# Two attention and feed-forward layers over sixteen sequences of 512 tokens

A Trainium2 kernel in raw Bass, and a series of changes to it. Each change is traced through the code, then its result is given.

Each engine traces its own `body` generator, over 64 slots on the compute engines, for `Body` objects numbered from -2 up, so one body works on stages of several batches at once; the second layer starts while the first ends. Scores are computed twice: into `s1`, from which the vector engine reduces row maxima into `maxs`, and into `st`, where two rows at `MROW` apply the maximum inside the matmul before the scalar engine's exponential writes `probs`. The maxima reach those rows as a high and a low part in `msp`, by way of a transpose, `mT` and two DMAs into `qs`. One PSUM bank, `work`, serves most other products and is passed around by `work_full` and `work_taken`. Explicit semaphores, most of them per layer with counts from `B.count`, `B.packs` and `B.use`, give the ordering between the engines.

## The inputs

The reference program's inputs, by name, type and shape:

~~~text
L0_attn_x: float32 [16, 512, 128]
L0_attn_W_DQ: float32 [64, 8]
L0_attn_W_UQ: float32 [8, 64]
L0_attn_W_DKV: float32 [128, 8]
L0_attn_W_UKV: float32 [16, 128]
L0_attn_W_QR: float32 [64, 8]
L0_attn_W_KR: float32 [64, 8]
L0_attn_W_O: float32 [8, 8]
L0_attn_q_norm_w: float32 [8]
L0_attn_k_norm_w: float32 [8]
L0_ffn_W_r: float32 [128, 128]
L0_ffn_W_k: float32 [128, 128]
L0_ffn_W_v: float32 [128, 128]
L0_ffn_mu_r: float32 [128]
L0_ffn_mu_k: float32 [128]
L1_attn_w_qkv: float32 [128, 384]
L1_attn_w_proj: float32 [128, 128]
L1_attn_b_proj: float32 [128]
L1_ffn_fc1_A: float32 [32, 128, 64]
L1_ffn_fc1_B: float32 [32, 64, 512]
L1_ffn_fc2_A: float32 [32, 512, 64]
L1_ffn_fc2_B: float32 [32, 64, 128]
L1_ffn_fc1_logits: float32 [32]
L1_ffn_fc2_logits: float32 [32]
~~~

## The kernel

This version passes the check below. Parts that the changes do not touch are left out, as marked.

~~~python
import collections
import math
from contextlib import ExitStack
from itertools import zip_longest
import numpy as np
import concourse.bass as bass
from concourse import mybir
F32 = mybir.dt.float32
BF16 = mybir.dt.bfloat16
I32 = mybir.dt.int32
U16 = mybir.dt.uint16
ALU = mybir.AluOpType
ACT = mybir.ActivationFunctionType
AX_X = mybir.AxisListType.X
P = 128
NB, T, D = 16, 512, 128
H, HD = 16, 8
NT = T // P
G = 4
NG = H // G
FF = 512
NF = FF // P
PRIM, RANK = 32, 64
NC = PRIM * RANK // P
VW = 32
SCALE = float(HD) ** -0.5
LN_EPS = 1e-5
RMS_EPS = 1.1920929e-07
NEG = -1e30
TWO_ONES = 1.0 + 0x3F80 / 2.0 ** 23
PHI = (1.0 + math.sqrt(5.0)) / 2.0
GELU_C, GELU_K = 0.7978845608028654, 0.044715
Q_PARTS = (0, 0, 1, 0, 1, 2)
K_PARTS = (0, 1, 0, 2, 1, 0)
TERMS = len(Q_PARTS)
BROW = 48
BIAS_ROWS = 4 * 3
MROW = BROW + BIAS_ROWS
KROWS = MROW + 2
E, HALF = 2, P // 2
STACK_DMAS = 2 * E * TERMS
MROW_DMAS = 2
FIRST, LAST = -2, NB
COMPOSE_FROM = 24
ST_BANKS, MAX_BANKS = 2, 4
PACKS = {
    0: (((0, 0),), ((2, 0), (2, 2)), ((0, 1),), ((1, 0), (3, 0)), ((0, 2),), ((1, 1), (3, 1)), ((0, 3),),
        ((2, 1), (2, 3)), ((1, 2), (3, 2)), ((1, 3), (3, 3))),
    1: tuple(((kt, j),) for kt in range(NT) for j in (1, 0, 3, 2)),
}
TILES = [[(p, pack, tile) for p, pack in enumerate(PACKS[layer]) for tile in pack] for layer in range(2)]
PACK_ROWS = len(PACKS[0])
EXPS = [len(PACKS[layer]) for layer in range(2)]
def beside_tiles(layer):
    seen, order = collections.Counter(), []
    for _, _, (kt, j) in TILES[layer]:
        e, qt = 1 - j % E, NT - 1 - kt
        order.append((e + E * seen[e, qt], qt))
        seen[e, qt] += 1
    return order
BESIDE = [beside_tiles(layer) for layer in range(2)]
def max_blocks(i):
    _, pack, tile = TILES[0][i]
    qt = BESIDE[0][i][1]
    if qt == 1:
        column, diagonal = 2 * P * pack.index(tile), (P, 3 * P)
    elif qt == NT - 1:
        column, diagonal = 0, (3 * P,)
    else:
        column, diagonal = (0 if qt == 2 else 3 * P), (2 * P, 3 * P)
    return column, (diagonal if tile == pack[-1] else None)
def max_column(j, qt):
    return 2 * NT * (j % E) + NT * (j // E) + qt
def place(layer, kt, j):
    if layer == 1:
        return G * kt + j, 0, T
    width = T - P * kt
    row, column = {0: (j, 0), 1: (G + j, 0), 3: (G + j, T - P), 2: (2 * G + j % 2, 2 * P * (j // 2))}[kt]
    return row, column, width
WORK_USES = {
# ... lines 81 to 89 left out
OTHER_WORK = {
# ... lines 91 to 94 left out
USES = [sorted(((n, use[2]) for n, use in WORK_USES[layer].items()), key=lambda n: WORK_USES[layer][n[0]][0])
        for layer in range(2)]
def bf16_parts(x):
    parts, left = [], np.asarray(x, np.float64)
    for _ in range(3):
        bits = left.astype(np.float32).view(np.uint32)
        bits = ((bits + 0x7FFF + ((bits >> 16) & 1)) >> 16).astype(np.uint32)
        parts.append(bits.astype(np.uint16))
        left = left - (bits << 16).view(np.float32).astype(np.float64)
    return parts
# ... lines 105 to 111 left out
    def sign_bits(x):
        return np.where(x > 0, 0x3F80, np.where(x < 0, 0xBF80, 0)).astype(np.uint16)
# ... lines 114 to 122 left out
class Body:
    def __init__(self, layer, number, i=None):
        self.layer, self.number, self.i = layer, number, i
        self.beside = None
    def has(self, off):
        return 0 <= self.number + off < NB
    def parity(self, off):
        return (self.number + off) % 2
    def due(self, name, slot):
        at = {**WORK_USES[self.layer], **OTHER_WORK[self.layer]}[name]
        return at[0] == slot and self.has(at[-1])
    def out(self, name, slot, more=0):
        at, later, off = WORK_USES[self.layer][name]
        return at + later + more == slot and self.has(off)
    def after(self, name, slot, later):
        at, off = OTHER_WORK[self.layer][name]
        return at + later == slot and self.has(off)
    def count(self, per, extra=0, off=0):
        fixed = per * (self.number + off) + extra
        return fixed if self.i is None else self.i * (2 * per) + fixed
    def packs(self, layer, u, number, off=0):
        return EXPS[layer] * (NG * (self.number + off) + u) + number
    def use(self, name):
        table = USES[self.layer]
        before = sum(1 for n in range(FIRST, self.number) for _, off in table if 0 <= n + off < NB)
        for n, off in table:
            if n == name:
                break
            before += self.has(off)
        return before if self.i is None else self.i * (2 * len(table)) + before
    def other_layers_uses(self, name):
        other = self.beside
        slot = WORK_USES[self.layer][name][0] + (other.layer == 0)
        table = USES[other.layer]
        before = sum(1 for n in range(FIRST, other.number) for _, off in table if 0 <= n + off < NB)
        return before + sum(1 for n, off in table if WORK_USES[other.layer][n][0] < slot and other.has(off))
def run(body):
    for _ in body:
        pass
def run_first_layer(eng, body):
    for n in range(FIRST + 2, LAST - 1):
        run(body(Body(0, n)))
def run_both_layers(body, n):
    old, new = Body(0, LAST - 1 + n), Body(1, FIRST + n)
    old.beside, new.beside = new, old
    for _ in zip_longest(body(old), body(new)):
        pass
def run_second_layer(eng, body):
    for n in range(FIRST + 2, LAST + 1):
        run(body(Body(1, n)))
def wait(eng, sem, value):
    if not isinstance(value, int) or value > 0:
        eng.wait_ge(sem, value)
def wait_apart(eng, sem, value, passed):
    if not isinstance(value, int):
        eng.wait_ge(sem, value)
        eng.sem_inc(passed, 1)
    elif value > 0:
        eng.wait_ge(sem, value)
def build(nc, a, out):
    x_in = a["L0_attn_x"]
    x1_dram = nc.dram_tensor("x1_between_layers", (NB, T, D), F32).ap()
    parts_dram = nc.dram_tensor("parts_scratch", (2, 3, P, T), BF16).ap()
# ... lines 186 to 193 left out
    with ExitStack() as ctx:
        def sb(name, shape, dt=F32):
            return ctx.enter_context(nc.sbuf_tensor(name, shape, dt))
        def sem(name):
            return ctx.enter_context(nc.semaphore(name))
        s1 = ctx.enter_context(nc.psum_tensor("scores_for_max", [P, MAX_BANKS, T], F32))
        st = ctx.enter_context(nc.psum_tensor("scores_transposed", [P, ST_BANKS, T], F32))
        acc = ctx.enter_context(nc.psum_tensor("pv_acc", [P, T], F32))
        work = ctx.enter_context(nc.psum_tensor("work", [P, T], F32))
# ... lines 203 to 271 left out
        S = []
        for layer in range(2):
            S.append({n: sem(f"{n}_{layer}") for n in (
                "x_loaded", "res_loaded", "parts_stored", "stack_loaded", "mrow_loaded", "x_stored",
                "work_full", "work_taken",
                "st_ready", "s1_ready", "pv_done",
                "exp_done", "acc_taken", "sq_done", "tanh_done", "part0_done", "part1_done", "root_done",
                "vals_done",
                "red_done", "msplit", "ln", "xn_done", "mix_done", "rms", "rest_done",
                "beside_done", "rec", "gelu", "hidden_done",
                "part2_done", "post",
                "pow_ln", "kact_done", "masked", "emul_pool", "k_done", "slots_moved")})
        block = ctx.enter_context(nc.Block())
        ENGINES = 5
        SETUP_LOADS, LATER_LOADS = 18, 10
        def border(eng, n):
            eng.drain().then_inc(ready, 1)
            eng.wait_ge(ready, ENGINES * n)
        stage_b1 = probs[:, 0:NC].rearrange("p a n -> p (a n)")
# ... lines 291 to 293 left out
        def load_for_compose(eng, n):
            stage, name = compose_loads[n]
            eng.dma_start(stage.rearrange("p (c n) -> p c n", c=NC),
                          a[name].rearrange("(c p) n -> p c n", p=P)).then_inc(compose_in[n], 16)
        @block.sync
        def _(sp):
# ... lines 300 to 321 left out
            def body(B):
                s, layer = S[B.layer], B.layer
                def load_stack(side):
                    wait_apart(sp, s["parts_stored"], B.count(32, 32, 1), passed)
                    wait_apart(sp, s["st_ready"], B.count(NG * EXPS[layer], 0), passed)
                    dst = (qs, ks)[side][B.parity(1)]
                    for t, part in enumerate((Q_PARTS, K_PARTS)[side]):
                        heads = parts_dram[side, part].rearrange("(h e d) n -> e d h n", e=E, d=HD)
                        for e in range(E):
                            row = HALF * e + HD * t
                            sp.dma_start(dst[row:row + HD, :, :], heads[e]).then_inc(s["stack_loaded"], 16)
                def load_x(off):
                    wait_apart(sp, s["xn_done"], B.count(NT, 0, off), passed)
                    sp.dma_start(x_tile[:], x_src[layer][B.count(1, off)].rearrange("(t p) f -> p t f", p=P)
                                 ).then_inc(s["x_loaded"], 16)
                for u in range(NG):
                    if u == 0 and B.number == FIRST:
                        load_x(2)
                    off = (u + 1) // NG
                    nu = (u + 1) % NG
                    if B.has(off):
                        wait_apart(sp, s["work_taken"], B.use(f"MT{u}") + 1, passed)
                        for part in range(2):
                            sp.dma_start(
                                qs[B.parity(off)][MROW + part::HALF, G // E * nu:G // E * nu + G // E, :]
                                .rearrange("e j (x n) -> e (j x) n", n=P),
                                mT[2 * NT * E * part:2 * NT * E * (part + 1), :]).then_inc(s["mrow_loaded"], 16)
                    if u == 0 and B.has(-1):
                        if layer == 0:
                            wait(sp, s["post"], B.count(2, 0, -1))
                        elif B.has(-2):
                            sp.wait_ge(s["work_taken"], Body(1, B.number - 1).use("PR") + 1)
                        sp.dma_start(x_res[:], x_src[layer][B.count(1, -1)].rearrange("(t p) f -> p t f", p=P)
                                     ).then_inc(s["res_loaded"], 16)
                    if u < 2 and B.has(1) and (layer == 1 or u == 0):
                        load_stack(u)
                        if layer == 0:
                            load_stack(1)
                    if u == 2 and B.has(3):
                        load_x(3)
                    if u == 3 and B.has(2):
                        wait_apart(sp, s["stack_loaded"], B.count(16 * STACK_DMAS, 0, 2), passed)
                        for side in range(2):
                            wait_apart(sp, s["part2_done"], B.count(2, side + 1, 2), passed)
                            sp.dma_start(parts_dram[side].rearrange("a f n -> f a n"), parts[:, side]
                                         ).then_inc(s["parts_stored"], 16)
                    yield
# ... lines 369 to 377 left out
            run(first)
            sp.wait_ge(setup_pool, 5)
            run(body(Body(0, FIRST + 1)))
            run_first_layer(sp, body)
            old = S[0]
            sp.wait_ge(old["xn_done"], NT * NB)
            sp.wait_ge(old["x_stored"], 16 * NT * (LAST - 2))
            sp.wait_ge(old["stack_loaded"], 16 * STACK_DMAS * NB)
# ... lines 386 to 401 left out
        def _(pe):
# ... lines 403 to 414 left out
            def compose_first(slot):
                c = (slot - COMPOSE_FROM) // 2
                if slot < COMPOSE_FROM or slot % 2 or c >= NC:
                    return
                if c == 0:
                    pe.wait_ge(setup_dve, 6)
                    pe.wait_ge(compose_in[1], 16)
                last = mm(st[:, 0, :], stage_a1[:, P * c:P * c + P], stage_b1[:, FF * c:FF * c + FF],
                          start=(c == 0), stop=(c == NC - 1))
                if c == NC - 1:
                    last.then_inc(setup_pe, 1)
            def compose_second(slot):
                f, c = slot // NC, slot % NC
                if slot == 0:
                    pe.wait_ge(setup_dve, 7)
                    pe.wait_ge(compose_in[2], 16)
                last = mm(st[:, 1, P * f:P * f + P], stage_a2[:, FF * c + P * f:FF * c + P * f + P],
                          stage_b2[:, P * c:P * c + P], start=(c == 0), stop=(c == NC - 1))
                if slot == NF * NC - 1:
                    last.then_inc(setup_pe, 1)
            def body(B):
                s, layer = S[B.layer], B.layer
                def claim(name):
                    wait(pe, s["work_taken"], B.use(name))
                    if B.beside:
                        wait(pe, S[B.beside.layer]["work_taken"], B.other_layers_uses(name))
                def taken_out(name):
                    pe.wait_ge(s["work_taken"], B.use(name) + 1)
# ... lines 443 to 507 left out
                def other(slot):
# ... lines 509 to 517 left out
                    if B.due(f"MT{u}", slot):
                        claim(f"MT{u}")
                        pe.wait_ge(s["msplit"], B.count(2 * NG, 2 * mu_ + 2, mo))
                        tr(work[0:2 * G * NT, 0:P // 2].bitcast(BF16), msp[:].rearrange("p a b -> p (a b)"),
                           identb[:]).then_inc(full, 1)
                    if B.due("XT", slot):
                        claim("XT")
                        pe.wait_ge(s["xn_done"], B.count(NT, NT, 2))
                        for t in range(NT):
                            last = tr(work[:, P * t:P * t + P], xn[:, t, :], ident[:])
                        last.then_inc(full, 1)
                    if layer == 0:
# ... lines 530 to 534 left out
                        if B.due("FV", slot):
                            claim("FV")
                            pe.wait_ge(s["kact_done"], B.count(1, 1, 1))
                            mm(work[:], wrkv[:, 2, :], fd[:], start=True, stop=True).then_inc(full, 1)
                        for t in range(NT):
                            if B.due(f"PJ{t}", slot):
# ... lines 541 to 561 left out
                    else:
# ... lines 563 to 582 left out
                            for t in range(NT):
                                last = mm(work[:, P * t:P * t + P],
                                          xnT[:, B.parity(1), 1 + P * t:1 + P * t + P], wqkv[:, 2 * P:3 * P],
                                          start=True, stop=True)
                            last.then_inc(full, 1)
                        for t in range(NT):
                            if B.out("Y", slot, t - WORK_USES[1]["Y"][1]):
                                if t == 0:
                                    claim("Y")
                                    pe.wait_ge(s["hidden_done"], B.count(NF, NF, 1))
                                for f in range(NF):
                                    last = mm(work[:, P * t:P * t + P], big[:, f, P * t:P * t + P], w2[:, f, :],
                                              start=(f == 0), stop=(f == NF - 1))
                                if t == NT - 1:
                                    last.then_inc(full, 1)
                        for side, name in enumerate(("QT", "KT")):
                            if B.due(name, slot):
                                claim(name)
                                if side == 0:
# ... lines 602 to 625 left out
            run_both_layers(body, 0)
            pe.wait_ge(S[0]["red_done"], NG * EXPS[0] * NB)
            run_both_layers(body, 1)
            border(pe, 1)
# ... lines 630 to 632 left out
        def _(act):
# ... lines 634 to 640 left out
            def body(B):
                s, layer = S[B.layer], B.layer
                full, taken = s["work_full"], s["work_taken"]
                def filled(name):
                    act.wait_ge(full, B.use(name) + 1)
                def other(slot):
                    u = slot // 16
                    mo, mu_ = (u + 1) // NG, (u + 1) % NG
                    if B.out(f"MT{u}", slot):
                        filled(f"MT{u}")
                        wait(act, s["mrow_loaded"], B.count(NG * 16 * MROW_DMAS, 16 * MROW_DMAS * mu_, mo))
                        fn(mT[:], work[0:2 * G * NT, 0:P // 2].bitcast(BF16), ACT.Copy).then_inc(taken, 1)
                    if B.out("XT", slot):
                        filled("XT")
                        fn(xnT[:, B.parity(2), 1:T + 1], work[:], ACT.Copy).then_inc(taken, 1)
                    for side, name in enumerate(("QT", "KT")):
                        if B.out(name, slot):
# ... lines 658 to 660 left out
                    if layer == 0:
                        if B.out("FR", slot):
                            filled("FR")
                            fn(fc[:], work[:], ACT.Tanh, scale=0.5).then_inc(taken, 1)
                        if B.out("FK", slot):
                            filled("FK")
                            fn(fd[:], work[:], ACT.Relu).then_inc(taken, 1)
                        for t in range(NT):
                            if B.out(f"PJ{t}", slot):
                                filled(f"PJ{t}")
                                if t == 0:
                                    wait(act, s["vals_done"], B.count(1, 0, 2))
                                fn(big[:, t, :], work[:], ACT.Copy).then_inc(taken, 1)
                        if B.due("VALUES", slot):
                            wait(act, s["pv_done"], B.count(NG * NT, 0))
                            fn(vals[:, B.parity(1), :, :, 0:HD],
                               big[:, :, 3 * P:4 * P].rearrange("p t (h d) -> p t h d", h=H), ACT.Copy
                               ).then_inc(s["vals_done"], 1)
                        if B.out("FT", slot):
# ... lines 680 to 682 left out
                            fn(ffn[:, B.parity(1)].rearrange("p t d -> p (t d)"), work[:], ACT.Copy, scale=0.5
                               ).then_inc(taken, 1)
                        if B.due("SQUARE", slot):
                            act.wait_ge(taken, B.use("PJ3") + 1)
                            fn(sqr[:], big[:, :, 0:2 * P], ACT.Square).then_inc(s["sq_done"], 1)
                        if B.due("ROOT", slot):
                            act.wait_ge(s["rms"], B.count(4, 3, 2))
                            fn(rrms[:], ssq[:], ACT.Sqrt).then_inc(s["root_done"], 1)
                    else:
                        for f in range(NF):
                            if B.out(f"H{f}", slot):
                                filled(f"H{f}")
                                wait(act, s["hidden_done"], B.count(NF, f, 1))
                                fn(fd[:], work[:], ACT.Copy)
                                fn(fa[:], work[:], ACT.Square, scale=GELU_K ** 0.5).then_inc(taken, 1)
                            if B.out(f"H{f}", slot, 2):
                                act.wait_ge(s["gelu"], B.count(NF, f + 1, 1))
# ... lines 700 to 714 left out
                def first_part(side):
                    filled(("QT", "KT")[side])
                    wait(act, s["parts_stored"], B.count(32, 0, 2))
                    fn(parts[:, side, 0, :], work[:], ACT.Copy).then_inc(s["part0_done"], 1)
                def second_part(side):
                    act.wait_ge(taken, B.use(("QT", "KT")[side]) + 1)
                    fn(parts[:, side, 1, :], rest[:, side], ACT.Copy).then_inc(s["part1_done"], 1)
                for u in range(NG):
                    for kt in range(NT):
                        for j in range(G):
                            number, pack, tile = TILES[layer][4 * kt + j]
                            if B.has(0) and tile == pack[-1]:
                                if layer == 0 and number == 0:
                                    wait(act, s["pv_done"], B.count(NG * NT, NT * (u - 1)))
                                if layer == 1 and j == 0:
                                    wait(act, s["pv_done"], B.count(NG * NT, NT * (u - 1) + kt + 1))
                                act.wait_ge(s["st_ready"], B.count(NG * EXPS[layer], EXPS[layer] * u + number + 1))
                                row = place(layer, *tile)[0] + (PACK_ROWS * (u % 2) if layer == 0 else 0)
# ... lines 733 to 742 left out
            run(body(Body(0, FIRST)))
            act.wait_ge(setup_pool, 5)
            run(body(Body(0, FIRST + 1)))
            act.wait_ge(stage_free, 3)
# ... lines 747 to 755 left out
        def _(dve):
            v = nc.vector
            def weigh(l):
                dve.wait_ge(compose_in[3 * l], 16)
                rows = (stage_a1, stage_b2)[l].rearrange("p (c n) -> p c n", c=NC)
                v.tensor_tensor(rows, rows, lcol[:, l, :].unsqueeze(2).broadcast_to([P, NC, P]),
                                ALU.mult).then_inc(setup_dve, 1)
            def set_up():
                dve.wait_ge(setup_in, 16 * SETUP_LOADS)
# ... lines 765 to 792 left out
                v.tensor_tensor(wcat[:], s1[:, 0, :].rearrange("p (a n) -> p a n", a=4),
                                blocks[:].unsqueeze(1).broadcast_to([P, 4, P]), ALU.mult)
                v.tensor_tensor(normw[:, 1, :], normw[:, 0, :], normw[:, 1, :], ALU.mult).then_inc(rep_chain, 1)
                dve.wait_ge(rep_chain, 4)
                other_map = wcat[:, 2, :].rearrange("p (h d) -> p h d", h=H)
# ... lines 798 to 800 left out
            def before_second_body():
                weigh(1)
                dve.wait_ge(later_in, 16 * LATER_LOADS)
                v.tensor_scalar(mu[:, 2:4], mu[:, 0:2], -1.0, 1.0, ALU.mult, ALU.add).then_inc(rep_chain, 1)
                dve.wait_ge(rep_chain, 5)
            def after_second_body():
                dve.wait_ge(setup_pe, 3)
                v.tensor_copy(w1[:], st[:, 0, :]).then_inc(stage_free, 1)
                dve.wait_ge(setup_pe, 4)
                v.tensor_scalar(w2[:].rearrange("p f d -> p (f d)"), st[:, 1, :], 0.5, None, ALU.mult
                                ).then_inc(stage_free, 1)
                v.memset(vals[:, 1], 0.0).then_inc(rep_chain, 1)
                dve.wait_ge(rep_chain, 6)
                v.memset(vals[:, 1, :, :, HD:HD + 1].rearrange("p t h d -> p (t h) d"), 1.0
                         ).then_inc(stage_free, 1)
            def body(B):
                s, layer = S[B.layer], B.layer
                full, taken = s["work_full"], s["work_taken"]
                def filled(name):
                    dve.wait_ge(full, B.use(name) + 1)
                def taken_out(name):
                    dve.wait_ge(taken, B.use(name) + 1)
                def link(op, name, per, n, off):
                    op.then_inc(s[name], 1)
                    dve.wait_ge(s[name], B.count(per, n, off))
                def first(u, kt):
                    mo, mu_ = (u + 1) // NG, (u + 1) % NG
                    if kt == 0 and B.has(mo):
                        m = maxs[:, mu_ % 2, :]
                        dve.wait_ge(s["red_done"], B.packs(layer, mu_ + 1, 0, mo))
                        link(v.tensor_scalar(msp[:, 0, :], m, -1.0, None, ALU.mult),
                             "msplit", 2 * NG, 2 * mu_ + 1, mo)
                        v.scalar_tensor_tensor(out=msp[:, 1, :], in0=m, scalar=-1.0, in1=msp[:, 0, :],
                                               op0=ALU.mult, op1=ALU.subtract).then_inc(s["msplit"], 1)
                def other(slot):
                    u = slot // 16
                    oo, ou = (-1, u + 2) if u < 2 else (0, u - 2)
                    if B.out(f"OT{u}", slot):
                        filled(f"OT{u}")
                        heads = work[:].rearrange("p (t j c) -> p t j c", t=NT, j=G)
                        link(v.reciprocal(rsum[:], heads[:, :, :, HD]), "rec", NG, ou + 1, oo)
                        if ou == 0 and layer == 0 and B.has(oo - 1):
                            dve.wait_ge(s["post"], B.count(2, 2, oo - 1))
                        v.tensor_tensor(
                            att[:, :, G * HD * ou:G * HD * (ou + 1)].rearrange("p t (j d) -> p t j d", j=G),
                            heads[:, :, :, 0:HD], rsum[:].unsqueeze(3).broadcast_to([P, NT, G, HD]),
                            ALU.mult).then_inc(taken, 1)
                    if B.due("LN", slot):
                        dve.wait_ge(s["x_loaded"], B.count(16, 16, 2))
                        for t in range(NT):
                            last = v.bn_stats(stats[:, t, :], x_tile[:, t, :])
                        last.then_inc(s["ln"], 1)
                        wait_apart(dve, s["ln"], B.count(3, 1, 2), passed)
                        for t in range(NT):
                            last = v.bn_aggr(mv[:, t, :], stats[:, t, :])
                        link(last, "ln", 3, 2, 2)
                        v.tensor_scalar(mv[:, :, 1], mv[:, :, 1], LN_EPS, None, ALU.add).then_inc(s["ln"], 1)
                    if B.due("NORM", slot):
                        dve.wait_ge(s["pow_ln"], B.count(1, 1, 2))
                        for t in range(NT):
                            v.tensor_scalar(xn[:, t, :], x_tile[:, t, :], mv[:, t, 0:1], rstd[:, t:t + 1],
                                            ALU.subtract, ALU.mult).then_inc(s["xn_done"], 1)
                    for side, name in enumerate(("QT", "KT")):
                        if B.out(name, slot, 1):
                            leave_rest(side)
                    if layer == 0:
                        if B.due("MIX", slot):
                            xt = xnT[:, B.parity(1), :]
                            for n, mix in enumerate((fa, fb)):
                                link(v.tensor_scalar(mix[:], xt[:, 1:T + 1], mu[:, n:n + 1], None, ALU.mult),
                                     "mix_done", 4, 2 * n + 1, 1)
# ... lines 872 to 874 left out
                        if B.out("FV", slot):
                            filled("FV")
                            v.scalar_tensor_tensor(out=fa[:], in0=fc[:], scalar=1.0, in1=work[:],
                                                   op0=ALU.add, op1=ALU.mult).then_inc(taken, 1)
                        if B.due("MEAN", slot):
                            dve.wait_ge(s["sq_done"], B.count(1, 1, 2))
# ... lines 881 to 892 left out
                    else:
# ... lines 894 to 898 left out
                        if B.out("PR", slot):
                            filled("PR")
                            dve.wait_ge(s["beside_done"], B.count(2, 2, -1))
                            wait(dve, s["x_stored"], B.count(16 * NT, 0, -1))
                            v.tensor_tensor(x_new[:].rearrange("p t d -> p (t d)"), work[:],
                                            x_res[:].rearrange("p t d -> p (t d)"), ALU.add).then_inc(taken, 1)
                def leave_rest(side):
                    filled(("QT", "KT")[side])
                    dve.wait_ge(s["part0_done"], B.count(2, side + 1, 2))
                    v.tensor_tensor(rest[:, side], work[:], parts[:, side, 0, :], ALU.subtract).then_inc(taken, 1)
                def gelu_inner(f):
                    taken_out(f"H{f}")
                    v.scalar_tensor_tensor(out=fb[:], in0=fa[:], scalar=1.0, in1=fd[:], op0=ALU.add,
                                           op1=ALU.mult).then_inc(s["gelu"], 1)
                def gelu_outer(f):
                    dve.wait_ge(s["tanh_done"], B.count(NF, f + 1, 1))
                    v.scalar_tensor_tensor(out=big[:, f, :], in0=fc[:], scalar=1.0, in1=fd[:],
                                           op0=ALU.add, op1=ALU.mult).then_inc(s["hidden_done"], 1)
                for u in range(NG):
                    for kt in range(NT):
                        first(u, kt)
                        so, su = (0, u + 2) if u < 2 else (1, u - 2)
                        for j in range(NT):
                            m = NT * kt + j
                            number, pack, tile = TILES[layer][m]
                            if B.has(so) and layer == 0 and tile == pack[-1]:
                                dve.wait_ge(s["s1_ready"], B.packs(0, su, number + 1, so))
                                bank = s1[:, B.packs(0, su, number, so) % MAX_BANKS, :]
                                jh, qt = BESIDE[0][m]
                                column = max_column(jh, qt)
                                if qt == 1:
                                    v.reduce_max(maxs[:, su % 2, column - NT:column + 1:NT],
                                                 bank.rearrange("p (b n) -> p b n", b=2), AX_X
                                                 ).then_inc(s["red_done"], 1)
                                elif qt == 0:
                                    wide = max_column(jh, 2)
                                    v.reduce_max(maxs[:, su % 2, wide:wide + 1], bank[:, 0:3 * P], AX_X)
                                    v.reduce_max(maxs[:, su % 2, column:column + 1], bank[:, 3 * P:T], AX_X
                                                 ).then_inc(s["red_done"], 1)
                                else:
                                    v.reduce_max(maxs[:, su % 2, column:column + 1], bank, AX_X
                                                 ).then_inc(s["red_done"], 1)
                            if B.has(so) and layer == 1 and j % 2 == 1:
                                dve.wait_ge(s["s1_ready"], B.packs(1, su, m + 1, so))
                                column = max_column(*BESIDE[1][m - 1])
                                bank = (B.packs(1, su, m, so) - 1) % MAX_BANKS
                                v.reduce_max(maxs[:, su % 2, :].rearrange("p (e x) -> p e x", e=E)[:, :, column],
                                             s1[:, bank:bank + 2, :], AX_X).then_inc(s["red_done"], 2)
                            other(16 * u + 4 * kt + j)
                            yield
            for slot, _ in enumerate(body(Body(0, FIRST))):
                if slot == OTHER_WORK[0]["NORM"][0]:
                    set_up()
            before_second_body()
            run(body(Body(0, FIRST + 1)))
            after_second_body()
            run_first_layer(dve, body)
# ... lines 956 to 962 left out
        @block.gpsimd
        def _(pool):
            g = nc.gpsimd
            g.memset(half[:], -0.5).then_inc(setup_pool, 1)
            pool.wait_ge(setup_pool, 1)
            g.memset(a_batch[:], T)
            def clear_first_buffers():
                g.memset(vals[:, 0], 0.0).then_inc(setup_pool, 1)
                g.memset(stacks[:, :, 0, :].bitcast(F32), 0.0).then_inc(setup_pool, 1)
                g.memset(stacks[:, :, 1, :].bitcast(F32), TWO_ONES).then_inc(setup_pool, 1)
                pool.wait_ge(setup_pool, 4)
                g.memset(vals[:, 0, :, :, HD:HD + 1].rearrange("p t h d -> p (t h) d"), 1.0).then_inc(setup_pool, 1)
                pool.wait_ge(setup_pool, 5)
            def body(B):
                s, layer = S[B.layer], B.layer
                def third_part(side):
                    pool.wait_ge(s["part1_done"], B.count(2, side + 1, 2))
                    g.tensor_tensor(parts[:, side, 2, :], rest[:, side], parts[:, side, 1, :],
                                    ALU.subtract).then_inc(s["part2_done"], 1)
                def store():
                    first = B.i is None and B.number == 1
                    if not first:
                        wait(pool, s["x_stored"], B.count(16 * NT, 0, -1))
                        g.tensor_tensor(slots_now[:, layer, :], slots_now[:, layer, :], a_batch[:], ALU.add
                                        ).then_inc(s["slots_moved"], 1)
                        wait_apart(pool, s["slots_moved"], B.count(1, 0, -1), passed)
                    if layer == 0:
                        pool.wait_ge(s["post"], B.count(2, 2, -1))
                    else:
                        pool.wait_ge(s["work_taken"], B.use("PR") + 1)
                    for t in range(NT):
                        g.indirect_dma_start(x_dst[layer],
                                             bass.IndirectOffsetOnAxis(slots_now[:, layer, t:t + 1], 0),
                                             x_new[:, t, :], None).then_inc(s["x_stored"], 16)
                def other(slot):
                    if B.due("STORE", slot):
                        store()
                    if B.after("LN", slot, 1):
                        pool.wait_ge(s["ln"], B.count(3, 3, 2))
                        g.tensor_tensor(rstd[:], mv[:, :, 1], half[:, 0:NT], ALU.pow).then_inc(s["pow_ln"], 1)
                    if layer == 0:
                        if B.out("FK", slot, 1):
                            pool.wait_ge(s["work_taken"], B.use("FK") + 1)
                            g.tensor_tensor(fd[:], fd[:], fd[:], ALU.mult).then_inc(s["kact_done"], 1)
                        if B.due("POST", slot):
                            pool.wait_ge(s["work_taken"], B.use("OT1") + 1)
                            pool.wait_ge(s["res_loaded"], B.count(16, 16, -1))
                            wait(pool, s["x_stored"], B.count(16 * NT, 0, -1))
                            g.tensor_tensor(x_new[:], x_res[:], att[:], ALU.add).then_inc(s["post"], 1)
                            pool.wait_ge(s["post"], B.count(2, 1, -1))
                            g.tensor_tensor(x_new[:], x_new[:], ffn[:, B.parity(-1)], ALU.add
                                            ).then_inc(s["post"], 1)
                        if B.after("SCALE_QK", slot, 1):
                            pool.wait_ge(s["rms"], B.count(4, 4, 2))
                            k = big[:, :, P:2 * P]
                            kh = k.rearrange("p t (h d) -> p t h d", h=H)
                            g.tensor_tensor(kh, kh, normw[:, 1, :].unsqueeze(1).unsqueeze(1)
                                            .broadcast_to([P, NT, H, HD]), ALU.mult).then_inc(s["k_done"], 1)
                            pool.wait_ge(s["k_done"], B.count(2, 1, 2))
                            g.tensor_tensor(k, k, big[:, :, 2 * P:3 * P], ALU.add).then_inc(s["k_done"], 1)
                    else:
                        if B.due("BESIDE", slot):
                            pool.wait_ge(s["res_loaded"], B.count(16, 16, -1))
                            g.tensor_tensor(x_res[:], x_res[:], ffn[:, B.parity(-1)], ALU.add
                                            ).then_inc(s["beside_done"], 1)
                            pool.wait_ge(s["beside_done"], B.count(2, 1, -1))
                            g.tensor_tensor(x_res[:], x_res[:], bproj[:].unsqueeze(1).broadcast_to([P, NT, D]),
                                            ALU.add).then_inc(s["beside_done"], 1)
                    for side, name in enumerate(("QT", "KT")):
                        if B.out(name, slot, 3):
                            third_part(side)
                def mask(off, u, kt):
                    exps = max(n for n, pack in enumerate(PACKS[0]) if (kt, G - 1) in pack) + 1
                    wait_apart(pool, s["exp_done"], B.count(NG * EXPS[0], EXPS[0] * u + exps, off), passed)
                    row, column, width = place(0, kt, 0)
                    row += PACK_ROWS * (u % 2)
                    if kt == 2:
                        diag = probs[:, row:row + G // 2, :].rearrange("p a (b n) -> p (a b) n", n=width)[:, :, 0:P]
                    else:
                        diag = probs[:, row:row + G, column:column + P]
                    g.affine_select(out=diag, in_=diag, compare_op=ALU.is_ge, fill=0.0, base=0,
                                    pattern=[[0, G], [1, P]], channel_multiplier=-1).then_inc(s["masked"], 1)
                for u in range(NG):
                    for kt in range(NT):
                        if layer == 0:
                            mo, mu_ = (-1, NG - 1) if u == 0 else (0, u - 1)
                            if kt < NT - 1 and B.has(mo):
                                mask(mo, mu_, kt + 1)
                            if kt == NT - 1 and B.has(0):
                                mask(0, u, 0)
                        if B.has(0) and layer == 1:
                            pool.wait_ge(s["exp_done"], B.count(64, 16 * u + 4 * kt + 4))
                            diag = probs[:, G * kt:G * kt + G, P * kt:P * kt + P]
                            g.tensor_tensor(diag, diag, near_bias[:, kt, :].unsqueeze(1).broadcast_to([P, G, P]),
                                            ALU.mult).then_inc(s["emul_pool"], 1)
                        for j in range(G):
                            other(16 * u + 4 * kt + j)
# ... lines 1060 to 1063 left out
            run(body(Body(0, FIRST + 1)))
            pool.wait_ge(later_in, 16 * LATER_LOADS)
            run_first_layer(pool, body)
            run_both_layers(body, 0)
# ... lines 1068 to 1071 left out
def kernel(**inputs):
# ... lines 1073 to 1100 left out
    for name, value in send.items():
        value = _np.ascontiguousarray(value)
        arrays[f"in_{name}_dram"] = value
        args[name] = nc.dram_tensor(f"in_{name}_dram", value.shape, _mybir.dt.from_np(value.dtype),
                                    kind="ExternalInput").ap()
    out = nc.dram_tensor("out_0_dram", (NB, T, D), _mybir.dt.float32, kind="ExternalOutput").ap()
# ... lines 1107 to 1110 left out
~~~

## The check

Each version is built for the chip and then run in the instruction-level simulator with its race detector on. The run must end, and the outputs must be finite and agree with the reference within bounds. A version can fail by a data race (a PSUM bank conflict among them), a semaphore race, a deadlock, NaN or inf, wrong values, a read of memory that it has not written, or a refusal by the build. The simulator fills memory that was never written with NaN and refuses most reads of bytes that still belong to an earlier tile.

## Change 1, to the kernel above

~~~diff
--- before.py
+++ after.py
@@ -27,7 +27,7 @@
 LN_EPS = 1e-5
 RMS_EPS = 1.1920929e-07
 NEG = -1e30
-TWO_ONES = 1.0 + 0x3F80 / 2.0 ** 23
+TWO_MINUS_ONES = -(1.0 + 0xBF80 / 2.0 ** 23)
 PHI = (1.0 + math.sqrt(5.0)) / 2.0
 GELU_C, GELU_K = 0.7978845608028654, 0.044715
 Q_PARTS = (0, 0, 1, 0, 1, 2)
@@ -42,7 +42,7 @@
 MROW_DMAS = 2
 FIRST, LAST = -2, NB
 COMPOSE_FROM = 24
-ST_BANKS, MAX_BANKS = 2, 4
+ST_BANKS, MAX_BANKS = 3, 3
 PACKS = {
     0: (((0, 0),), ((2, 0), (2, 2)), ((0, 1),), ((1, 0), (3, 0)), ((0, 2),), ((1, 1), (3, 1)), ((0, 3),),
         ((2, 1), (2, 3)), ((1, 2), (3, 2)), ((1, 3), (3, 3))),
@@ -823,15 +823,6 @@
                 def link(op, name, per, n, off):
                     op.then_inc(s[name], 1)
                     dve.wait_ge(s[name], B.count(per, n, off))
-                def first(u, kt):
-                    mo, mu_ = (u + 1) // NG, (u + 1) % NG
-                    if kt == 0 and B.has(mo):
-                        m = maxs[:, mu_ % 2, :]
-                        dve.wait_ge(s["red_done"], B.packs(layer, mu_ + 1, 0, mo))
-                        link(v.tensor_scalar(msp[:, 0, :], m, -1.0, None, ALU.mult),
-                             "msplit", 2 * NG, 2 * mu_ + 1, mo)
-                        v.scalar_tensor_tensor(out=msp[:, 1, :], in0=m, scalar=-1.0, in1=msp[:, 0, :],
-                                               op0=ALU.mult, op1=ALU.subtract).then_inc(s["msplit"], 1)
                 def other(slot):
                     u = slot // 16
                     oo, ou = (-1, u + 2) if u < 2 else (0, u - 2)
@@ -916,11 +907,12 @@
                                            op0=ALU.add, op1=ALU.mult).then_inc(s["hidden_done"], 1)
                 for u in range(NG):
                     for kt in range(NT):
-                        first(u, kt)
                         so, su = (0, u + 2) if u < 2 else (1, u - 2)
                         for j in range(NT):
                             m = NT * kt + j
                             number, pack, tile = TILES[layer][m]
+                            if B.has(so) and m == 0:
+                                wait(dve, s["msplit"], B.count(2 * NG, 2 * (su - 1), so))
                             if B.has(so) and layer == 0 and tile == pack[-1]:
                                 dve.wait_ge(s["s1_ready"], B.packs(0, su, number + 1, so))
                                 bank = s1[:, B.packs(0, su, number, so) % MAX_BANKS, :]
@@ -938,12 +930,12 @@
                                 else:
                                     v.reduce_max(maxs[:, su % 2, column:column + 1], bank, AX_X
                                                  ).then_inc(s["red_done"], 1)
-                            if B.has(so) and layer == 1 and j % 2 == 1:
+                            if B.has(so) and layer == 1:
                                 dve.wait_ge(s["s1_ready"], B.packs(1, su, m + 1, so))
-                                column = max_column(*BESIDE[1][m - 1])
-                                bank = (B.packs(1, su, m, so) - 1) % MAX_BANKS
-                                v.reduce_max(maxs[:, su % 2, :].rearrange("p (e x) -> p e x", e=E)[:, :, column],
-                                             s1[:, bank:bank + 2, :], AX_X).then_inc(s["red_done"], 2)
+                                column = max_column(*BESIDE[1][m])
+                                v.reduce_max(maxs[:, su % 2, column:column + 1],
+                                             s1[:, B.packs(1, su, m, so) % MAX_BANKS, :], AX_X
+                                             ).then_inc(s["red_done"], 1)
                             other(16 * u + 4 * kt + j)
                             yield
             for slot, _ in enumerate(body(Body(0, FIRST))):
@@ -969,7 +961,7 @@
             def clear_first_buffers():
                 g.memset(vals[:, 0], 0.0).then_inc(setup_pool, 1)
                 g.memset(stacks[:, :, 0, :].bitcast(F32), 0.0).then_inc(setup_pool, 1)
-                g.memset(stacks[:, :, 1, :].bitcast(F32), TWO_ONES).then_inc(setup_pool, 1)
+                g.memset(stacks[:, :, 1, :].bitcast(F32), TWO_MINUS_ONES).then_inc(setup_pool, 1)
                 pool.wait_ge(setup_pool, 4)
                 g.memset(vals[:, 0, :, :, HD:HD + 1].rearrange("p t h d -> p (t h) d"), 1.0).then_inc(setup_pool, 1)
                 pool.wait_ge(setup_pool, 5)
@@ -1042,8 +1034,18 @@
                         diag = probs[:, row:row + G, column:column + P]
                     g.affine_select(out=diag, in_=diag, compare_op=ALU.is_ge, fill=0.0, base=0,
                                     pattern=[[0, G], [1, P]], channel_multiplier=-1).then_inc(s["masked"], 1)
+                def split_max(u):
+                    mo, mu_ = (u + 1) // NG, (u + 1) % NG
+                    if B.has(mo):
+                        m = maxs[:, mu_ % 2, :]
+                        pool.wait_ge(s["red_done"], B.packs(layer, mu_ + 1, 0, mo))
+                        g.tensor_copy(msp[:, 0, :], m).then_inc(s["msplit"], 1)
+                        pool.wait_ge(s["msplit"], B.count(2 * NG, 2 * mu_ + 1, mo))
+                        g.tensor_tensor(msp[:, 1, :], m, msp[:, 0, :], ALU.subtract).then_inc(s["msplit"], 1)
                 for u in range(NG):
                     for kt in range(NT):
+                        if kt == 0:
+                            split_max(u)
                         if layer == 0:
                             mo, mu_ = (-1, NG - 1) if u == 0 else (0, u - 1)
                             if kt < NT - 1 and B.has(mo):
~~~

The split of `maxs` into `msp` moves to GpSimd without negation, `stacks` gets another constant, and `s1` and `st` take three banks each with one layer-1 reduction per bank. Two things are to be checked: whether `TWO_MINUS_ONES` times the new `msp` values still subtracts the maximum in every column, and whether the `msplit` wait orders each `maxs` overwrite after `split_max` has read that half.

`TWO_MINUS_ONES` is a negative float32 with exponent field 127 and mantissa 0xBF80, so its bits are 0xBF80BF80. Both bfloat16 halves are 0xBF80, which is -1.0, in even and odd columns alike. `split_max` puts the rounded maximum in `msp[:, 0, :]` and the remainder `m` minus that in `msp[:, 1, :]`. The two rows at `MROW` therefore contribute minus the maximum in every column; the sign has moved from `msp` into the constant.

Groups alternate halves by `su % 2`, so group `su` overwrites the half of group `su - 2`. `split_max` raises `msplit` twice per group, the second time with its last read of `m`. The vector wait is 8 per batch plus 2 × (`su` - 1), which covers the groups up to `su - 2`; for `su` 0 and 1 these are groups 2 and 3 of the batch before. It stands at `m == 0`, ahead of the group's first `reduce_max`. In return `split_max` waits for `red_done`, which rises by 10 per group in layer 0 and 16 in layer 1, as `EXPS` says. PSUM holds 3 + 3 + 1 + 1 = 8 banks.

Verdict: it passes the check.

Result: the version passed the check.

## Change 2, to the kernel above

~~~diff
--- before.py
+++ after.py
@@ -42,7 +42,7 @@
 MROW_DMAS = 2
 FIRST, LAST = -2, NB
 COMPOSE_FROM = 24
-ST_BANKS, MAX_BANKS = 2, 4
+ST_BANKS, MAX_BANKS = 3, 3
 PACKS = {
     0: (((0, 0),), ((2, 0), (2, 2)), ((0, 1),), ((1, 0), (3, 0)), ((0, 2),), ((1, 1), (3, 1)), ((0, 3),),
         ((2, 1), (2, 3)), ((1, 2), (3, 2)), ((1, 3), (3, 3))),
@@ -855,11 +855,6 @@
                             last = v.bn_aggr(mv[:, t, :], stats[:, t, :])
                         link(last, "ln", 3, 2, 2)
                         v.tensor_scalar(mv[:, :, 1], mv[:, :, 1], LN_EPS, None, ALU.add).then_inc(s["ln"], 1)
-                    if B.due("NORM", slot):
-                        dve.wait_ge(s["pow_ln"], B.count(1, 1, 2))
-                        for t in range(NT):
-                            v.tensor_scalar(xn[:, t, :], x_tile[:, t, :], mv[:, t, 0:1], rstd[:, t:t + 1],
-                                            ALU.subtract, ALU.mult).then_inc(s["xn_done"], 1)
                     for side, name in enumerate(("QT", "KT")):
                         if B.out(name, slot, 1):
                             leave_rest(side)
@@ -938,12 +933,12 @@
                                 else:
                                     v.reduce_max(maxs[:, su % 2, column:column + 1], bank, AX_X
                                                  ).then_inc(s["red_done"], 1)
-                            if B.has(so) and layer == 1 and j % 2 == 1:
+                            if B.has(so) and layer == 1:
                                 dve.wait_ge(s["s1_ready"], B.packs(1, su, m + 1, so))
-                                column = max_column(*BESIDE[1][m - 1])
-                                bank = (B.packs(1, su, m, so) - 1) % MAX_BANKS
-                                v.reduce_max(maxs[:, su % 2, :].rearrange("p (e x) -> p e x", e=E)[:, :, column],
-                                             s1[:, bank:bank + 2, :], AX_X).then_inc(s["red_done"], 2)
+                                column = max_column(*BESIDE[1][m])
+                                v.reduce_max(maxs[:, su % 2, column:column + 1],
+                                             s1[:, B.packs(1, su, m, so) % MAX_BANKS, :], AX_X
+                                             ).then_inc(s["red_done"], 1)
                             other(16 * u + 4 * kt + j)
                             yield
             for slot, _ in enumerate(body(Body(0, FIRST))):
@@ -1000,6 +995,11 @@
                     if B.after("LN", slot, 1):
                         pool.wait_ge(s["ln"], B.count(3, 3, 2))
                         g.tensor_tensor(rstd[:], mv[:, :, 1], half[:, 0:NT], ALU.pow).then_inc(s["pow_ln"], 1)
+                    if B.due("NORM", slot):
+                        pool.wait_ge(s["pow_ln"], B.count(1, 1, 2))
+                        for t in range(NT):
+                            g.tensor_scalar(xn[:, t, :], x_tile[:, t, :], mv[:, t, 0:1], rstd[:, t:t + 1],
+                                            ALU.subtract, ALU.mult).then_inc(s["xn_done"], 1)
                     if layer == 0:
                         if B.out("FK", slot, 1):
                             pool.wait_ge(s["work_taken"], B.use("FK") + 1)
~~~

The `NORM` step moves from the vector engine to GpSimd, and `s1` and `st` take three banks each, with layer 1 reducing one bank at a time. Two things are to be checked: whether GpSimd's writes of `xn` and reads of `mv` and `x_tile` are ordered against those buffers' other users, and whether `red_done` releases each `s1` bank only after its reduction.

The vector engine raises `ln` three times per batch, the last time with the write of `mv[:, :, 1]`, having waited for `x_loaded` before. For batch b GpSimd waits for 3b + 3 on `ln`, writes `rstd`, and waits for b + 1 on `pow_ln` before `NORM`, so its inputs are complete. Its four instructions raise `xn_done` by `NT`. The tensor engine needs 4b + 4 for `XT`, and `load_x(3)` needs 4b + 4 before refilling `x_tile`. The next `LN` waits for that load, so `mv` too is rewritten only after `NORM`. Before the next `NORM`, `third_part` has waited for `part1_done` of the keys, which stem from `XT`, so `xn` has been read.

In layer 1 tile `m` waits for `B.packs(1, su, m + 1, so)` on `s1_ready`, reads the bank of its own index modulo 3, and adds 1 to `red_done` with that `reduce_max`. The count passes a tile only when its bank has been read, and reaches `EXPS[1]` = 16 per group. PSUM holds 3 + 3 + 1 + 1 = 8 banks.

Verdict: it passes the check.

Result: the version passed the check.

## Change 3, on top of change 1

~~~diff
--- before.py
+++ after.py
@@ -42,7 +42,7 @@
 MROW_DMAS = 2
 FIRST, LAST = -2, NB
 COMPOSE_FROM = 24
-ST_BANKS, MAX_BANKS = 3, 3
+ST_BANKS, MAX_BANKS = 2, 4
 PACKS = {
     0: (((0, 0),), ((2, 0), (2, 2)), ((0, 1),), ((1, 0), (3, 0)), ((0, 2),), ((1, 1), (3, 1)), ((0, 3),),
         ((2, 1), (2, 3)), ((1, 2), (3, 2)), ((1, 3), (3, 3))),
@@ -930,12 +930,12 @@
                                 else:
                                     v.reduce_max(maxs[:, su % 2, column:column + 1], bank, AX_X
                                                  ).then_inc(s["red_done"], 1)
-                            if B.has(so) and layer == 1:
+                            if B.has(so) and layer == 1 and j % 2 == 1:
                                 dve.wait_ge(s["s1_ready"], B.packs(1, su, m + 1, so))
-                                column = max_column(*BESIDE[1][m])
-                                v.reduce_max(maxs[:, su % 2, column:column + 1],
-                                             s1[:, B.packs(1, su, m, so) % MAX_BANKS, :], AX_X
-                                             ).then_inc(s["red_done"], 1)
+                                column = max_column(*BESIDE[1][m - 1])
+                                bank = (B.packs(1, su, m, so) - 1) % MAX_BANKS
+                                v.reduce_max(maxs[:, su % 2, :].rearrange("p (e x) -> p e x", e=E)[:, :, column],
+                                             s1[:, bank:bank + 2, :], AX_X).then_inc(s["red_done"], 2)
                             other(16 * u + 4 * kt + j)
                             yield
             for slot, _ in enumerate(body(Body(0, FIRST))):
~~~

The bank counts return to two for `st` and four for `s1`, and layer 1 again reduces two banks per instruction, with `split_max` still on GpSimd. Two things are to be checked: whether `bank:bank + 2` and `column` select the two tiles covered by the `s1_ready` wait, and whether `red_done` increments of 2 satisfy `split_max` and bank reuse only after the maxima are written.

A layer-1 group has 16 packs of one tile, so `B.packs(1, su, m, so)` is a multiple of 16 plus `m`. The reduction runs at odd `m`, so `bank` is 0 or 2 and `bank:bank + 2` stays inside four banks; these are the banks of tiles m - 1 and m. The wait for `B.packs(1, su, m + 1, so)` on `s1_ready` covers both. In `BESIDE[1]` the heads run 0, 1, 2, 3 for each `kt`, with `qt` = 3 - `kt`. A pair is heads 0 and 1 or heads 2 and 3, and `max_column` gives `qt` and 8 + `qt`, or 4 + `qt` and 12 + `qt`. `column` comes from the even head, lies below 8, and the view `p e x` reaches `column` and `column` + 8 in the order of the banks.

One `reduce_max` writes both maxima and then adds 2 to `red_done`, so no count between the two tiles is ever visible. Eight pairs add 16 per group, which is `EXPS[1]`, the step in the wait of `split_max`. The vector wait on `msplit` at `m == 0` precedes the first reduction at `m` 1. The banks sum to 4 + 2 + 1 + 1 = 8.

Verdict: it passes the check.

Result: the version passed the check.

## Change 4, to the kernel above

~~~diff
--- before.py
+++ after.py
@@ -912,8 +912,8 @@
                                            op1=ALU.mult).then_inc(s["gelu"], 1)
                 def gelu_outer(f):
                     dve.wait_ge(s["tanh_done"], B.count(NF, f + 1, 1))
-                    v.scalar_tensor_tensor(out=big[:, f, :], in0=fc[:], scalar=1.0, in1=fd[:],
-                                           op0=ALU.add, op1=ALU.mult).then_inc(s["hidden_done"], 1)
+                    v.scalar_tensor_tensor(out=big[:, f, :], in0=fc[:], scalar=1.0, in1=work[:],
+                                           op0=ALU.add, op1=ALU.mult).then_inc(taken, 1)
                 for u in range(NG):
                     for kt in range(NT):
                         first(u, kt)
~~~

The function `gelu_outer` now reads `work` instead of `fd` and increments `taken` instead of `hidden_done`. Two things are to be checked: whether `work` still holds the projection of `H{f}` when `gelu_outer` reads it, and whether the increments of `work_taken` and `hidden_done` match the counts that `B.use` and the waits for `NF` per body expect.

For each `f` the scalar engine copies `work` into `fd`, squares it into `fa`, and raises `taken` with the `Square`. That increment gives `work` back: the tensor engine's claim for `H1` counts it and may then write the next projection. `gelu_outer(0)` comes later, after `gelu_inner` and the tanh. Its wait, 1 on `tanh_done` for batch 0, follows the scalar engine only, so nothing orders its read of `work` against the `H1` matmul, which writes the same bank. The Trainium skill's page "PSUM — Partial Sum Buffer" says that two engines on one bank and quadrant at once collide and are not arbitrated.

`taken` now rises twice per `H{f}`, 4 too many per body, while `B.use` counts one per use, so later claims pass early. `hidden_done` is never raised, yet the scalar engine waits for 1 before it copies `H1` and the tensor engine for 4 before `Y`. These waits could never pass, but neither the `H1` matmul nor `gelu_outer(0)` stands behind them, so the unordered read of `work` is met first.

Verdict: it fails with a data race.

Result: the version failed with a data race.

~~~text
PsumBankConflict: PSUM bank conflict (core 0): DVE READ(work) and the earlier PE WRITE(work) both use PSUM bank 7, partitions 0-31, and nothing orders them: the earlier instruction is PE instruction #5125 and engine DVE is only synchronized with PE instructions through #5116. Two engines may not access one 2048-byte PSUM bank within the same 32-partition quadrant at the same time, reads included and whether or not their bytes overlap (here partitions 0-127 on PE and 0-127 on DVE): the bank is one single-ported RAM per partition and the hardware does not arbitrate. On trn2 the NEFF runs to completion and NRT reports TRAINIUM_NC_ERROR_TYPE_PSUM_COLLISION (NRT_EXEC_COMPLETED_WITH_ERR, code 1004), a colliding read can return corrupted data and a colliding Activation or DVE write is mostly dropped; measured for every pairing of a PE write, an Activation read or write and a DVE read or write in one block, clean across quadrants and across banks. Order the two with a semaphore wait, or put them on different banks. (neuron-cc's scheduler fences such pairs, in a pass concourse does not run; Tile serializes the accesses to each PSUM bank.)
[cut]
~~~
